# A change to a kernel

A Trainium2 kernel in raw Bass. Each change is traced through the code before it is run; then its result is given, and at the end why.

## The inputs

The reference program's inputs, by name, type and shape:

~~~text
x: float32 [32, 256, 256]
ctx_1024: float32 [32, 77, 256]
g_xattn: float32 [2]
g_ffn: float32 [2]
L0_xattn_Wq: float32 [256, 256]
L0_xattn_bq: float32 [256]
L0_xattn_Wkv: float32 [512, 256]
L0_xattn_bkv: float32 [512]
L0_xattn_Wo: float32 [256, 256]
L0_xattn_bo: float32 [256]
L0_ffn_w_freq_real: float32 [256, 256]
L0_ffn_w_freq_imag: float32 [256, 256]
L0_ffn_bias: float32 [256]
L1_xattn_wq: float32 [256, 256]
L1_xattn_wk: float32 [256, 256]
L1_xattn_wv: float32 [256, 256]
L1_xattn_wo: float32 [256, 256]
L1_xattn_rel_bias: float32 [32, 16]
L1_ffn_gate_w: float32 [8, 256]
L1_ffn_w_up: float32 [8, 512, 256]
L1_ffn_w_down: float32 [8, 256, 512]
L1_ffn_expert_bias: float32 [8]
~~~

## The kernel

This version passes the check below. Parts that the changes do not touch are left out, as marked.

~~~python
import math
from contextlib import ExitStack, contextmanager
import numpy as np
import concourse.bass as bass
from concourse import mybir
F32, F32R, BF16 = mybir.dt.float32, mybir.dt.float32r, mybir.dt.bfloat16
U32, I32 = mybir.dt.uint32, mybir.dt.int32
ALU, ACT, AX = mybir.AluOpType, mybir.ActivationFunctionType, mybir.AxisListType
P = 128
B, T, D = 32, 256, 256
S = 77
H, DH = 16, 16
G, HG = 2, 8
NC, NK = T // P, D // P
S0, S1 = 64, S - 64
NJ = HG // 2
MAIN, REST = HG * S0, HG * S1
KEYS = MAIN + REST
VW = DH + 1
GV = HG * VW
E, HID = 8, 512
NH = HID // P
TOK = B * T
PAIRS = B // 2
CAP = TOK + P
IDLE = E * CAP
NT = 2 * TOK // P + E
DEEP = 8
ROW = D + 1
EPS = 1e-5
LINE = T + S - 1
# ... lines 32 to 34 left out
    rp = np.abs(distance)
    exact = nb // 2
    ratio = np.log(np.maximum(rp, 1).astype(np.float32) / np.float32(exact))
    large = exact + (ratio / np.float32(math.log(most / exact)) * np.float32(nb - exact)).astype(np.int32)
    return (distance > 0) * nb + np.where(rp < exact, rp, np.minimum(large, nb - 1))
def constants():
    p = np.arange(P)
    ident = np.eye(P)
    head_of_dim = p[:, None] // DH == np.arange(HG)
# ... lines 44 to 51 stand in the diff
    hot[buckets(S - 1 - k), k] = 1
    a = 2 * np.pi * (np.outer(np.arange(D), np.arange(D)) % D) / D
    f = np.float32
    return {
        "c_ident": ident.astype(f), "c_head_of_dim": head_of_dim.astype(f), "c_head_of_rest": head_of_rest.astype(f),
        "c_expand": expand.astype(f), "c_before": before.astype(f), "c_hot": hot.astype(f),
        "c_cos": np.cos(a).astype(f), "c_sin": np.sin(a).astype(f),
    }
WQ0, WK0, WO0, WQ1, WK1, WO1, WF, WV0, WV1 = range(9)
WQ, WK, WO = (WQ0, WQ1), (WK0, WK1), (WO0, WO1)
def build(nc, a, out):
    acc = out
    sorted_rows = nc.dram_tensor("sorted_rows", [IDLE + P, ROW], F32, kind="Internal").ap()
    bias_line = nc.dram_tensor("bias_line", [H, LINE], F32, kind="Internal").ap()
# ... lines 66 to 68 left out
    def sbuf(ctx, name, shape, dt=F32):
        return ctx.enter_context(nc.sbuf_tensor(name, shape, dt))
    with keep:
        sems = {}
        def sem(name):
            if name not in sems:
                sems[name] = keep.enter_context(nc.semaphore(name))
            return sems[name]
        bank = [keep.enter_context(nc.psum_tensor(f"bank{i}", [P, 512], F32)) for i in range(5, 8)]
        sc = keep.enter_context(nc.psum_tensor("scores", [P, 5, 512], F32))
        bankA, bankB, bankC = bank
        ident = sbuf(keep, "ident", [P, P])
# ... lines 81 to 85 left out
        sb1 = lambda name, shape, dt=F32: sbuf(part1, name, shape, dt)
# ... lines 87 to 91 left out
        head_of_dim = sb1("head_of_dim", [P, HG])
        head_of_rest = sb1("head_of_rest", [P, HG])
        expand = sb1("expand", [P, KEYS], F32R)
        ident_b = sb1("ident_b", [P, P], BF16)
        ident_r = sb1("ident_r", [P, P], F32R)
# ... lines 97 to 105 left out
        table = sb1("table", [32, H])
        rows_each = sb1("rows_each", [P, NC])
        half_power = sb1("half_power", [P, NC])
        bias_hi = sb1("bias_hi", [P, G, NJ + 1, T], F32R)
        bias_lo = sb1("bias_lo", [P, G, NJ + 1, T], F32R)
        bias_t = sb1("bias_t", [P, NC, G, KEYS], BF16)
# ... lines 112 to 117 left out
        var = [sb1(f"var{u}", [P, NC]) for u in range(2)]
        rstd = [sb1(f"rstd{u}", [P, NC]) for u in range(2)]
        t_hi = [sb1(f"t_hi{u}", [P, NK, T], F32R) for u in range(2)]
        t_lo = [sb1(f"t_lo{u}", [P, NK, T], F32R) for u in range(2)]
        q_hi = [sb1(f"q_hi{u}", [P, G, T], F32R) for u in range(2)]
        q_lo = [sb1(f"q_lo{u}", [P, G, T], F32R) for u in range(2)]
        ctx = [sb1(f"ctx{u}", [P, NK, S]) for u in range(2)]
        c_hi = sb1("c_hi", [P, NK, 2, 2 * S0 + REST], F32R)
        c_lo = sb1("c_lo", [P, NK, 2, 2 * S0 + REST], F32R)
# ... lines 127 to 141 stand in the diff
        e1 = sb1("e1", [P, NC, E])
        score = sb1("score", [P, NC, E])
        biased = sb1("biased", [P, NC, E])
        top = sb1("top", [P, NC, E])
        top_i = sb1("top_i", [P, NC, E], U32)
        top_f = sb1("top_f", [P, NC, 2])
        hot = sb1("hot", [P, 2, NC, E])
        hot_s = sb1("hot_s", [P, 2, NC, E])
# ... lines 150 to 161 left out
        tiles_i = sb1("tiles_i", [P, E], I32)
        tiles_f = sb1("tiles_f", [P, E])
        until = sb1("until", [P, E])
        shift = sb1("shift", [P, E])
        step_of = sb1("step_of", [P, E])
        tile_no, rows_f, expert_f, past = (xn[0][:].rearrange("p c d -> p (c d)")[0:1, NT:2 * NT], xn[0][:].rearrange("p c d -> p (c d)")[0:1, 0:NT], xn[1][:].rearrange("p c d -> p (c d)")[0:1, 0:NT],
                                  xn[1][:].rearrange("p c d -> p (c d)")[0:1, NT:2 * NT])
        zero_rows = sb1("zero_rows", [P, ROW])
# ... lines 170 to 177 stand in the diff
                   (WQ1, "L1_xattn_wq"), (WK1, "L1_xattn_wk"), (WO1, "L1_xattn_wo"), (WV1, "L1_xattn_wv"))
        rflat = [r[:].rearrange("p j c d -> p (j c d)") for r in routed]
# ... lines 180 to 188 stand in the diff
        line_sb = vflat[0:H, 2600:2600 + LINE]
        bias_t_rest_f = vflat[:, 2048:2048 + NC * G * REST].rearrange("p (c g h s) -> p c g h s", c=NC, g=G, h=HG)
        bank_ht = (sc[:, 4], bankC[:])
        SMALL = 16 * 16
        TABLES = 16 * (2 + HG + 4 * NC)
        LINKS = 52
        TOKEN_BANKS = ((0, 0), (0, 1), (G, 0), (1, 0), (1, 1))
        def view(t, offset, dims, part0=0, parts=P):
            row = t[:].ap[0][0]
            return bass.AP(t, part0 * row + offset, [[row, parts], *dims])
# ... lines 199 to 206 left out
        ids = [sb2(f"ids{i}", [P, 1], U32) for i in range(DEEP)]
        xt_hi = [sb2(f"xt_hi{i}", [P, NK, P], F32R) for i in range(2)]
        xt_lo = [sb2(f"xt_lo{i}", [P, NK, P], F32R) for i in range(2)]
        relu = [sb2(f"relu{i}", [P, HID]) for i in range(2)]
        h = [sb2(f"h{i}", [P, HID]) for i in range(2)]
        ht_hi = [sb2(f"ht_hi{i}", [P, NH, P], F32R) for i in range(2)]
        ht_lo = [sb2(f"ht_lo{i}", [P, NH, P], F32R) for i in range(2)]
        y = [sb2(f"y{i}", [P, D]) for i in range(DEEP)]
# ... lines 215 to 221 stand in the diff
            return t[0] * per + (t[1] * per + more)
        def wait(engine, name, value):
            if not isinstance(value, int) or value > 0:
                engine.wait_ge(sem(name), value)
        def half(do, a, early, slots):
            def fill(slot):
                for stage, *args in slots.get(slot, ()):
                    do[stage](*args)
# ... lines 230 to 234 left out
            do["by_token"](*a, 2)
            do["join_max"](*a, 0)
            do["queries_low"](*a, 0)
            do["by_token"](*a, 3)
            do["by_token"](*a, 4)
            do["join_max"](*a, 1)
            if early:
                do["queries_low"](*a, 1)
# ... lines 243 to 259 stand in the diff
            do["sums"](*a, 0, 1)
            fill(8)
            do["sums"](*a, 1, 0)
            fill(9)
            do["sums"](*a, 1, 1)
            fill(10)
        def steps(*parts):
            return {n: [step for part in parts for step in part.get(n, ())] for n in range(1, 11)}
# ... lines 268 to 282 left out
        def part1_order(do, fori):
            every = ("queries", "by_token", "join_max", "queries_low", "turn_max", "by_key", "exp", "sums", "turn", "turn_low", "output",
                     "norm", "ffn", "gate", "choose", "columns", "weights", "places", "stats0", "spread", "weigh", "send", "split_ctx", "keys", "values",
# ... lines 286 to 291 left out
            def third_half(t, more):
                n = (t[0], t[1] + 1)
                half(do, (0, t, 1), False, steps(ffn_steps(1, t), spread_steps(1, 1, t), {
                    5: [("split_ctx", 0, n), ("split_ctx", 1, n)], 7: [("keys", 0, n)]} if more else {}))
            def fourth_half(t, more):
                n = (t[0], t[1] + 1)
                extra = (spread_steps(0, 0, n), {3: [("keys", 1, n)], 5: [("values", 0, n)], 7: [("values_rest", 0, n)]},
# ... lines 299 to 308 left out
            for l in range(2):
                do["keys"](l, start)
# ... lines 311 to 341 left out
        def in_order(fori, up, x_turn, down, h_turn):
            def step(k, j, end=None):
                if end is None or j + 1 < end:
                    up(k, j + 1)
                if end is None or j + 2 < end:
# ... lines 347 to 364 left out
        def _(sp):
            small = [
                (ident[:], a["c_ident"]), (head_of_dim[:], a["c_head_of_dim"]), (head_of_rest[:], a["c_head_of_rest"]),
# ... lines 368 to 379 left out
            with nc.allow_non_contiguous_dma(reason="two small biases"):
                for dst, src in small:
                    sp.dma_start(dst, src).then_inc(sem("small_in"), 16)
            sp.dma_start(fft_in[:, 0], a["c_cos"].rearrange("(k p) n -> p k n", p=P)).then_inc(sem("fft_in"), 16)
            sp.dma_start(fft_in[:, 1], a["c_sin"].rearrange("(k p) n -> p k n", p=P)).then_inc(sem("fft_in"), 16)
            sp.dma_start(fft_in[:, 2], a["L0_ffn_w_freq_real"].rearrange("(k p) n -> p k n", p=P)).then_inc(sem("fft_in"), 16)
            sp.dma_start(fft_in[:, 3], a["L0_ffn_w_freq_imag"].rearrange("(k p) n -> p k n", p=P)).then_inc(sem("fft_in"), 16)
            for w, name in WEIGHTS:
                sp.dma_start(w_raw[w], a[name].rearrange("(k p) n -> p k n", p=P)).then_inc(sem("w_in"), 16)
# ... lines 389 to 394 left out
            for e in range(2):
                sp.dma_start(bias_f[e * S0:(e + 1) * S0],
                             bass.AP(line, e * LINE, [[1, S0], [2 * LINE, G * NJ], [1, T]])).then_inc(sem("tab_in"), 16)
            for hh in range(HG):
                sp.dma_start(bias_rest_f[hh * S1:(hh + 1) * S1],
                             bass.AP(line, hh * LINE + S0, [[1, S1], [HG * LINE, G], [1, T]])).then_inc(sem("tab_in"), 16)
            for c in range(NC):
                for g in range(G):
                    start = g * HG * LINE + c * P
                    sp.dma_start(bias_t_f[:, c, g], bass.AP(line, start, [[1, P], [LINE, HG], [1, S0]])).then_inc(sem("tab_in"), 16)
                    sp.dma_start(bias_t_rest_f[:, c, g], bass.AP(line, start + S0, [[1, P], [LINE, HG], [1, S1]])).then_inc(sem("tab_in"), 16)
# ... lines 406 to 409 left out
            def loads(t):
                for u in range(2):
                    wait(sp, f"c_hi_ready{u}", num(t, 1, 0))
                    wait(sp, f"c_lo_ready{u}", num(t, 1, 0))
                    sp.dma_start(ctx[u][:], a["ctx_t"][bass.ds(num(t, 2, u), 1), :, :]
                                 .rearrange("b (k p) s -> p (b k) s", p=P)).then_inc(sem(f"ctx_in{u}"), 16)
            def load_x(u, t):
                wait(sp, f"x_added{u}", num(t, 3, 0))
                sp.dma_start(x[u][:], a["x_rows"][bass.ds(num(t, 2 * T, u * T), T), :]
                             .rearrange("(c p) d -> p c d", p=P)).then_inc(sem(f"x_in{u}"), 16)
            def store_x(u, t):
                sp.wait_ge(sem(f"x_added{u}"), num(t, 3, 3))
                sp.dma_start(acc[bass.ds(num(t, 2 * T, u * T), T), :].rearrange("(c p) d -> p c d", p=P), x_end[:])\
# ... lines 423 to 440 left out
            def load(k, j):
# ... lines 442 to 445 left out
                row = sp.value_load(tile_table[0:1, bass.ds(k * DEEP + j, 1)], min_val=0, max_val=IDLE)
                sp.dma_start(xe[j % DEEP][:], sorted_rows[bass.ds(row, P), :]).then_inc(sem(f"xe_in{j % DEEP}"), 16)
            for j in range(DEEP):
                load(0, j)
            with sp.Fori(0, NT // DEEP - 1) as k:
                for j in range(DEEP):
                    load(k, DEEP + j)
        @block.gpsimd
        def _(pool):
            pool.memset(half_power[:], -0.5).then_inc(sem("consts"), 1)
            pool.memset(rows_each[:], float(T)).then_inc(sem("consts"), 1)
# ... lines 457 to 463 stand in the diff
                      allow_small_or_imprecise_dtypes=True).then_inc(sem("consts"), 1)
            pool.iota(run[:], pattern=[[CAP, E]], base=0, channel_multiplier=0,
                      allow_small_or_imprecise_dtypes=True).then_inc(sem("consts"), 1)
            pool.iota(token_id[:], pattern=[[P, NC]], base=0, channel_multiplier=1,
                      allow_small_or_imprecise_dtypes=True).then_inc(sem("consts"), 1)
            pool.iota(tile_table[:, 0:NT], pattern=[[1, NT]], base=0, channel_multiplier=0).then_inc(sem("consts"), 1)
            pool.iota(own_row[:], pattern=[[0, 1]], base=0, channel_multiplier=1,
                      allow_small_or_imprecise_dtypes=True).then_inc(sem("consts"), 1)
# ... lines 472 to 479 left out
            for e in range(2):
                for l in range(2):
                    for u in range(2):
                        pool.memset(view(vb, (l * 2 + u) * G * NJ * GV + e * VW + DH,
                                         [[NJ * GV, G], [GV + 2 * VW, NJ], [1, 1]], e * S0, S0), 1.0).then_inc(sem("v_ones"), 1)
                pool.wait_ge(sem("v_ones"), 4 * (e + 1))
            pool.wait_ge(sem("small_in"), SMALL)
            for l in range(2):
                for u in range(2):
                    for g in range(G):
                        pool.tensor_copy(vr[:, l, u, g, :, DH], head_of_rest[0:REST, :]).then_inc(sem("v_ones"), 1)
            def split_ctx(u, t):
                pool.wait_ge(sem(f"c_hi_ready{u}"), num(t, 1, 1))
                pool.tensor_tensor(c_lo[:, :, u, 0:2 * S0].rearrange("p k (e s) -> p k e s", e=2),
                                  ctx[u][:, :, None, 0:S0].to_broadcast([P, NK, 2, S0]),
                                  c_hi[:, :, u, 0:2 * S0].rearrange("p k (e s) -> p k e s", e=2), ALU.subtract)
                pool.tensor_tensor(c_lo[:, :, u, 2 * S0:].rearrange("p k (h s) -> p k h s", h=HG),
                                  ctx[u][:, :, None, S0:S].to_broadcast([P, NK, HG, S1]),
                                  c_hi[:, :, u, 2 * S0:].rearrange("p k (h s) -> p k h s", h=HG), ALU.subtract)\
                   .then_inc(sem(f"c_lo_ready{u}"), 1)
            def pow_var(s, u, t):
                pool.wait_ge(sem(f"var_ready{u}"), num(t, 4, s + 1))
                pool.tensor_tensor(rstd[u][:], var[u][:], half_power[:], ALU.pow).then_inc(sem(f"rstd_ready{u}"), 1)
            def norm(s, u, t):
                if s < 2:
                    pool.wait_ge(sem(f"xn_ready{u}"), num(t, 4, s + 1))
                    pool.tensor_tensor(x[u][:], x[u][:], (bo_row, ffn_row)[s][:, None, :].to_broadcast([P, NC, D]), ALU.add)\
                        .then_inc(sem(f"x_biased{u}"), 1)
            def spread(l, u, t, n):
# ... lines 509 to 521 stand in the diff
                pool.wait_ge(sem(f"hot_ready{u}"), num(t, 1, 1))
                wait(pool, f"routed_ready{u}", num(t, 1, 0))
                wait(pool, f"scattered{u}", num(t, 64, 0))
                for j in range(2):
                    last = pool.tensor_tensor(hot_s[:, j], hot[:, j], score[:], ALU.mult)
                last.then_inc(sem(f"halved{u}"), 1)
                step = 1
                for width in (4, 2):
                    pool.wait_ge(sem(f"halved{u}"), num(t, 3, step))
# ... lines 531 to 550 left out
            pool.wait_ge(sem("consts"), 12)
# ... lines 552 to 574 left out
        def _(act):
            act.wait_ge(sem("small_in"), SMALL)
            act.activation(gates[:], gates[:], ACT.Tanh).then_inc(sem("gates_ready"), 1)
            act.activation(expand[:], expand_raw, ACT.Copy).then_inc(sem("small_copied"), 1)
            act.activation(ident_r[:], ident[:], ACT.Copy).then_inc(sem("small_copied"), 1)
            act.activation(ident_b[:], ident[:], ACT.Copy).then_inc(sem("small_copied"), 1)
            act.activation(before_b[:], before_f[:], ACT.Copy).then_inc(sem("small_copied"), 1)
            act.activation(wg_hi[:], wg_raw[:], ACT.Copy).then_inc(sem("small_copied"), 1)
            act.wait_ge(sem("w_in"), 16 * len(WEIGHTS))
            act.wait_ge(sem("gates_ready"), 1)
            for w, _name in WEIGHTS:
                scale = gates[:, WO.index(w):WO.index(w) + 1] if w in WO else 1.0
                act.activation(w_hi[:, w], w_raw[w], ACT.Copy, scale=scale).then_inc(sem("w_hi_ready"), 1)
            act.wait_ge(sem("wf_sum"), 1)
            act.activation(w_hi[:, WF], wf_full, ACT.Copy).then_inc(sem("w_hi_ready"), 1)
            act.wait_ge(sem("tab_in"), TABLES)
            act.activation(bias_hi[:, :, 0:NJ, :], bias_f[:].rearrange("p (g j) t -> p g j t", g=G), ACT.Copy).then_inc(sem("bias_hi_ready"), 1)
            act.activation(bias_hi[0:REST, :, NJ, :], bias_rest_f, ACT.Copy).then_inc(sem("bias_hi_ready"), 1)
            act.activation(bias_t[:, :, :, 0:MAIN], bias_t_f.rearrange("p c g h s -> p c g (h s)"), ACT.Copy).then_inc(sem("bias_t_ready"), 1)
            act.activation(bias_t[:, :, :, MAIN:KEYS], bias_t_rest_f.rearrange("p c g h s -> p c g (h s)"), ACT.Copy).then_inc(sem("bias_t_ready"), 1)
            act.wait_ge(sem("setup_vec"), 1)
            act.activation(mark_act[:], gates[:, 0:1], ACT.Copy).then_inc(sem("setup_act"), 1)
            def split_ctx(u, t):
                act.wait_ge(sem(f"ctx_in{u}"), num(t, 16, 16))
                if u == 0:
                    wait(act, "v_done1", num(t, 2, 0))
                act.activation(c_hi[:, :, u, 0:2 * S0].rearrange("p k (e s) -> p k e s", e=2),
                               ctx[u][:, :, None, 0:S0].to_broadcast([P, NK, 2, S0]), ACT.Copy)
                act.activation(c_hi[:, :, u, 2 * S0:].rearrange("p k (h s) -> p k h s", h=HG),
                               ctx[u][:, :, None, S0:S].to_broadcast([P, NK, HG, S1]), ACT.Copy).then_inc(sem(f"c_hi_ready{u}"), 1)
            def keys(l, t):
                act.wait_ge(sem(f"k_done{l}"), num(t, 1, 1))
                for u in range(2):
                    wait(act, f"kb_ready{l}{u}", num(t, 4, 0))
                for g in range(G):
                    last = act.activation(k_hi[:, l, g].rearrange("p u s -> p (u s)"), (bankA, bankC)[l][:, g * 2 * SP:(g + 1) * 2 * SP],
                                          ACT.Identity, bias=bk[:, l, g:g + 1])
                last.then_inc(sem(f"k_hi_ready{l}"), 1)
            def turn(name, u, t, more):
                act.wait_ge(sem(f"turned{u}"), num(t, len(TURNS), TURNS.index(name) + 1))
                act.activation(t_hi[u][:].rearrange("p k t -> p (k t)"), bankC[:], ACT.Copy).then_inc(sem(f"t_hi_ready{u}"), 1)
            def queries(u, t, l):
                act.wait_ge(sem(f"q_done{u}"), num(t, 2, l + 1))
# ... lines 618 to 633 stand in the diff
                        .then_inc(sem(f"exp_done{u}"), 1)
            def choose(u, t):
                act.wait_ge(sem(f"z_done{u}"), num(t, 1, 1))
                act.activation(es[u][:].rearrange("p c e -> p (c e)"), bankB[:, 0:NC * E], ACT.Exp, scale=-1.0)\
                    .then_inc(sem(f"es_ready{u}"), 1)
            def weigh(u, t):
                act.wait_ge(sem(f"weight_ready{u}"), num(t, 1, 1))
                wait(act, f"scattered{u}", num(t, 64, 0))
                for j in range(2):
                    for c in range(NC):
                        last = act.activation(routed[u][:, j, c, 0:D], xr[:, c, :], ACT.Copy, scale=weight[u][:, j, c:c + 1])
                last.then_inc(sem(f"routed_ready{u}"), 1)
            part1_order({"split_ctx": split_ctx, "keys": keys, "turn": turn, "queries": queries, "turn_max": turn_max,
                         "exp": exp, "choose": choose, "weigh": weigh}, act.Fori)
            for n in range(2 * E):
                act.wait_ge(sem(f"raw_in{n % 4}"), 16 * (n // 4 + 1))
                act.activation((up_hi, down_hi)[n % 2][:, n // 2], raw[n % 4][:], ACT.Copy).then_inc(sem("part_hi"), 1)
            def xt_part(k, j):
                act.wait_ge(sem("xe_used"), k * DEEP + (j + 1))
                act.activation(xt_hi[j % 2][:].rearrange("p k t -> p (k t)"), sc[:, j % 2, 0:D], ACT.Copy).then_inc(sem("xt_hi_ready"), 1)
            def up_part(k, j):
                act.wait_ge(sem("up_done"), k * DEEP + (j + 1))
                act.activation(relu[j % 2][:], sc[:, 2 + j % 2, :], ACT.Relu).then_inc(sem("relu_ready"), 1)
            def down_part(k, j):
# ... lines 658 to 660 left out
                act.activation(y[j % DEEP][:], (bankA, bankB)[j % 2][:, 0:D], ACT.Copy, scale=gates[:, 3:4]).then_inc(sem("y_ready"), 1)
            def ht_part(k, j):
                act.wait_ge(sem("ht_done"), k * DEEP + (j + 1))
                act.activation(ht_hi[j % 2][:].rearrange("p k t -> p (k t)"), bank_ht[j % 2], ACT.Copy).then_inc(sem("ht_hi_ready"), 1)
            in_order(act.Fori, up_part, xt_part, down_part, ht_part)
        @block.vector
        def _(dve):
# ... lines 668 to 672 left out
            dve.wait_ge(sem("fft_in"), 64)
            dve.tensor_scalar(fft_neg, fft_in[:, 3], -1.0, None, ALU.mult).then_inc(sem("fft_uv_out"), 1)
            dve.wait_ge(sem("fft_uv"), 1)
            dve.tensor_copy(fft_ut, sc[:, 0, :].rearrange("p (k n) -> p k n", k=NK)).then_inc(sem("fft_uv_out"), 1)
            dve.tensor_copy(fft_vt, sc[:, 1, :].rearrange("p (k n) -> p k n", k=NK)).then_inc(sem("fft_uv_out"), 1)
            dve.wait_ge(sem("line_done"), 1)
            dve.tensor_copy(line_sb, sc[0:H, 2, 0:LINE]).then_inc(sem("line_ready"), 1)
# ... lines 680 to 684 left out
            for n, (w, _name) in enumerate(WEIGHTS):
                dve.wait_ge(sem("w_hi_ready"), n + 1)
                scale = gates[:, WO.index(w):WO.index(w) + 1] if w in WO else 1.0
                last = dve.scalar_tensor_tensor(out=w_lo[:, w], in0=w_raw[w], scalar=scale, in1=w_hi[:, w],
# ... lines 689 to 693 left out
            dve.tensor_scalar(wf_full, sc[:, 4, :].rearrange("p (k n) -> p k n", k=NK), wf_gate[:, 0:1], None, ALU.mult)\
# ... lines 695 to 699 left out
            dve.tensor_tensor(bias_lo[:, :, 0:NJ, :], bias_f[:].rearrange("p (g j) t -> p g j t", g=G), bias_hi[:, :, 0:NJ, :], ALU.subtract)
            dve.tensor_tensor(bias_lo[0:REST, :, NJ, :], bias_rest_f, bias_hi[0:REST, :, NJ, :], ALU.subtract).then_inc(sem("bias_lo_ready"), 1)
            dve.wait_ge(sem("bias_t_ready"), 2)
            dve.wait_ge(sem("bias_lo_ready"), 1)
            dve.wait_ge(sem("consts"), 12)
            dve.tensor_copy(mark_dve[:], gates[:, 0:1]).then_inc(sem("setup_vec"), 1)
            dve.wait_ge(sem("v_ones"), 16)
            def keys(l, t):
# ... lines 708 to 713 left out
            def stats_of(s, u, t):
                rows = x_end if s == 3 else x[u]
                if s == 0:
                    dve.wait_ge(sem(f"x_in{u}"), num(t, 16, 16))
                for c in range(NC):
                    last = dve.bn_stats(stats[u][:, c], rows[:, c])
# ... lines 720 to 725 left out
            def norm(s, u, t):
                dve.wait_ge(sem(f"rstd_ready{u}"), num(t, 4, s + 1))
                if s == 3:
                    wait(dve, f"routed_ready{1 - u}", num(t, 1, u))
                rows, to = (x_end, xr) if s == 3 else (x[u], xn[u])
                for c in range(NC):
                    last = dve.tensor_scalar(to[:, c], rows[:, c], mv[u][:, c, 0:1], rstd[u][:, c:c + 1], ALU.subtract, ALU.mult)
# ... lines 733 to 737 left out
            def add_x(s, u, t):
# ... lines 739 to 741 left out
                else:
                    wait(dve, f"x_out{1 - u}", num(t, 16, 16 * u))
# ... lines 744 to 747 left out
            def values(u, t):
                dve.wait_ge(sem(f"v_done{u}"), num(t, 2, 1))
                for l in range(2):
                    for e in range(2):
                        dst = view(vb, (l * 2 + u) * G * NJ * GV + e * VW, [[NJ * GV, G], [GV + 2 * VW, NJ], [1, DH]], e * S0, S0)
                        pat = [[P, G], [2 * DH, NJ], [1, DH]]
                        src = view(bankA, l * D + e * DH, pat, e * S0, S0)
                        if l == 0:
                            last = dve.tensor_tensor(dst, src, view(bv_row, e * DH, pat, e * S0, S0), ALU.add)
                        else:
                            last = dve.tensor_copy(dst, src)
                last.then_inc(sem(f"v_ready{u}"), 1)
            def values_rest(u, t):
                dve.wait_ge(sem(f"v_done{u}"), num(t, 2, 2))
                wait(dve, f"v_ready{1 - u}", num(t, 2, 2 * u))
                link(dve.tensor_tensor(v_tmp[:], bankA[0:REST, 0:D], bv_row[0:REST, :], ALU.add), t)
                for g in range(G):
                    mask = head_of_rest[0:REST, :, None].to_broadcast([REST, HG, DH])
                    dve.tensor_tensor(vr[:, 0, u, g, :, 0:DH], v_tmp[:, g * P:(g + 1) * P].rearrange("p (h d) -> p h d", h=HG), mask, ALU.mult)
                    last = dve.tensor_tensor(vr[:, 1, u, g, :, 0:DH], bankA[0:REST, D + g * P:D + (g + 1) * P].rearrange("p (h d) -> p h d", h=HG), mask, ALU.mult)
                last.then_inc(sem(f"v_ready{u}"), 1)
            def queries_low(u, t, l, g):
                dve.wait_ge(sem(f"q_hi_ready{u}"), num(t, 2 * G, l * G + G))
                dve.scalar_tensor_tensor(
                    out=q_lo[u][:, g], in0=bankA[:, g * T:(g + 1) * T], scalar=bq[:, g:g + 1] if l == 0 else bk[:, 1, g:g + 1],
                    in1=q_hi[u][:, g], op0=ALU.add, op1=ALU.subtract).then_inc(sem(f"q_lo_ready{u}"), 1)
            def by_token(u, t, l, n):
# ... lines 775 to 789 stand in the diff
                o = sc[:, c, 0:H * VW].rearrange("p (h v) -> p h v", v=VW)
                dve.wait_ge(sem(f"pvc_done{u}"), num(t, 2 * NC, l * NC + c + 1))
                link(dve.reciprocal(rden[:, c], o[:, :, DH]), t)
                dve.tensor_tensor(xn[u][:, c].rearrange("p (h d) -> p h d", d=DH), o[:, :, 0:DH],
                                  rden[:, c, :, None].to_broadcast([P, H, DH]), ALU.mult).then_inc(sem(f"attn_ready{u}"), 1)
            def choose(u, t):
                dve.wait_ge(sem(f"es_ready{u}"), num(t, 1, 1))
                link(dve.tensor_scalar(e1[:], es[u][:], 1.0, None, ALU.add), t)
                wait(dve, f"weight_ready{1 - u}", num(t, 1, u))
# ... lines 799 to 808 left out
            def columns(u, t):
# ... lines 810 to 814 left out
                wait(dve, f"ranks_done{1 - u}", num(t, 1, u))
                dve.tensor_tensor(hot_sum[:], hot[:, 0], hot[:, 1], ALU.add).then_inc(sem(f"hot_ready{u}"), 1)
            def places(u, t):
# ... lines 818 to 828 left out
                wait(dve, f"scattered{u}", num(t, 64, 0))
# ... lines 830 to 837 left out
            part1_order({
                "keys": keys, "stats0": lambda u, t: stats_of(0, u, t), "norm": norm, "turn_low": turn_low,
# ... lines 840 to 877 left out
            def xt_part(k, j):
# ... lines 879 to 883 left out
                dve.tensor_tensor(xt_lo[j % 2][:].rearrange("p k t -> p (k t)"), sc[:, j % 2, 0:D],
                                  xt_hi[j % 2][:].rearrange("p k t -> p (k t)"), ALU.subtract).then_inc(sem("xt_lo_ready"), 1)
            def up_part(k, j):
                dve.wait_ge(sem("relu_ready"), k * DEEP + (j + 1))
                dve.scalar_tensor_tensor(out=h[j % 2][:], in0=sc[:, 2 + j % 2, :], scalar=0.0, in1=relu[j % 2][:], op0=ALU.max, op1=ALU.mult)\
# ... lines 889 to 895 left out
        def _(pe):
            def product(dst, pairs):
                for n, (w, m) in enumerate(pairs):
                    last = pe.matmul(dst, w, m, start=n == 0, stop=n == len(pairs) - 1)
                return last
            cos, sin, re, im = (fft_in[:, n] for n in range(4))
            pe.wait_ge(sem("fft_in"), 64)
            pe.wait_ge(sem("fft_uv_out"), 1)
            for m in range(NK):
                part = slice(m * P, (m + 1) * P)
                product(sc[:, 0, m * D:(m + 1) * D], [(w[:, k, part], f[:, k]) for w, f in ((re, cos), (im, sin)) for k in range(NK)])
                last = product(sc[:, 1, m * D:(m + 1) * D], [(w[:, k, part], f[:, k]) for w, f in ((re, sin), (fft_neg, cos)) for k in range(NK)])
            last.then_inc(sem("fft_uv"), 1)
            pe.wait_ge(sem("small_in"), SMALL)
            product(sc[0:H, 2, 0:LINE], [(table[:], hot_raw)]).then_inc(sem("line_done"), 1)
            pe.wait_ge(sem("fft_uv_out"), 3)
            for m in range(NK):
                part = slice(m * P, (m + 1) * P)
                last = product(sc[:, 4, m * D:(m + 1) * D], [(w[:, k, part], f[:, k]) for w, f in ((fft_ut, cos), (fft_vt, sin)) for k in range(NK)])
            last.then_inc(sem("fft_done"), 1)
            def keys(l, t):
# ... lines 917 to 919 left out
                if l == 0:
                    wait(pe, "q_lo_ready0", num(t, 2 * G, 0))
                for g in range(G):
                    part = slice(g * P, (g + 1) * P)
                    last = product((bankA, bankC)[l][:, g * 2 * SP:(g + 1) * 2 * SP],
                                   [(w[:, WK[l], k, part], m[:, k, :, S0:S0 + SP]) for k in range(NK)
                                    for w, m in passes(w_hi, w_lo, c_hi, c_lo)])
# ... lines 927 to 929 left out
            def values(u, t):
                if u == 0:
                    wait(pe, "q_lo_ready1", num(t, 2 * G, 0))
# ... lines 933 to 935 left out
                product(bankA[:], [(m[:, k, u, 0:P], w[:, WV0:WV0 + 2, k]) for k in range(NK)
                                   for m, w in passes(c_hi, c_lo, w_hi, w_lo)]).then_inc(sem(f"v_done{u}"), 1)
            def values_rest(u, t):
                pe.wait_ge(sem(f"v_ready{u}"), num(t, 2, 1))
                product(bankA[0:REST], [(m[:, k, u, P:P + REST], w[:, WV0:WV0 + 2, k]) for k in range(NK)
                                        for m, w in passes(c_hi, c_lo, w_hi, w_lo)]).then_inc(sem(f"v_done{u}"), 1)
            def turn(name, u, t, more):
# ... lines 943 to 950 left out
                rows = xr if name == "t3" else xn[u]
                for k in range(NK):
                    for c in range(NC):
                        last = pe.transpose(bankC[:, k * T + c * P:k * T + (c + 1) * P], rows[:, c, k * P:(k + 1) * P], ident[:])
# ... lines 955 to 958 left out
            def rows_by(name, u, w, t):
                turned(name, u, t)
                for c in range(NC):
                    part = slice(c * P, (c + 1) * P)
                    last = product(bankB[:, c * D:(c + 1) * D],
                                   [(m[:, k, part], n[:, w, k]) for k in range(NK) for m, n in passes(t_hi[u], t_lo[u], w_hi, w_lo)])
                last.then_inc(sem(f"o_done{u}"), 1)
            def output(l, u, t):
                if (u, l) == (0, 0):
                    wait(pe, "place_ready1", num(t, 1, 0))
# ... lines 969 to 973 left out
            def queries(u, t, l):
# ... lines 975 to 977 left out
                for g in range(G):
                    part = slice(g * P, (g + 1) * P)
                    last = product(bankA[:, g * T:(g + 1) * T],
                                   [(w[:, WQ[l], k, part], m[:, k]) for k in range(NK) for w, m in passes(w_hi, w_lo, t_hi[u], t_lo[u])])
                last.then_inc(sem(f"q_done{u}"), 1)
            def by_token(u, t, l, n):
                if n == 0:
                    pe.wait_ge(sem(f"kb_ready{l}{u}"), num(t, 4, 4))
                if n in (0, 2):
                    pe.wait_ge(sem(f"q_hi_ready{u}"), num(t, 2 * G, l * G + n // 2 + 1))
                if n < NC:
                    wait(pe, f"attn_ready{1 - u}", num(t, 2 * NC, (l + u) * NC + n + 1 - NC))
# ... lines 990 to 1018 stand in the diff
                    pe.wait_ge(sem(f"exp_done{u}"), num(t, 2 * (G + 1), (l + 1) * (G + 1)))
# ... lines 1020 to 1026 stand in the diff
                    last.then_inc(sem(f"pvc_done{u}"), 1)
            def gate(u, t):
                turned("t3", u, t)
                for c in range(NC):
                    part = slice(c * P, (c + 1) * P)
                    last = product(bankB[:, c * E:(c + 1) * E],
                                   [(m[:, k, part], n[:, k]) for k in range(NK) for m, n in passes(t_hi[u], t_lo[u], wg_hi, wg_lo)])
                last.then_inc(sem(f"z_done{u}"), 1)
            def places(u, t):
# ... lines 1036 to 1042 left out
            part1_order({
                "keys": keys, "keys_taken": keys_taken, "values": values, "values_rest": values_rest, "turn": turn, "output": output, "ffn": ffn,
                "queries": queries, "by_token": by_token, "turn_max": turn_max, "by_key": by_key, "sums": sums, "gate": gate,
# ... lines 1046 to 1051 left out
            def x_turn(k, j):
# ... lines 1053 to 1055 left out
                for n in range(NK):
                    last = pe.transpose(sc[:, j % 2, n * P:(n + 1) * P], xe[j % DEEP][:, n * P:(n + 1) * P], ident[:])
                last.then_inc(sem("xe_used"), 1)
            experts = {}
            def up(k, j):
# ... lines 1061 to 1063 left out
                product(sc[:, 2 + j % 2], [(m[:, n], w.rearrange("p e n -> p (e n)")[:, bass.ds(e * (NK * HID) + n * HID, HID)]) for n in range(NK)
                                           for m, w in passes(xt_hi[j % 2], xt_lo[j % 2], up_hi[:], up_lo[:])]).then_inc(sem("up_done"), 1)
            def h_turn(k, j):
# ... lines 1067 to 1069 left out
                for n in range(NH):
                    last = pe.transpose(bank_ht[j % 2][:, n * P:(n + 1) * P], h[j % 2][:, n * P:(n + 1) * P], ident[:])
                last.then_inc(sem("ht_done"), 1)
            def down(k, j):
# ... lines 1074 to 1078 left out
                product((bankA, bankB)[j % 2][:, 0:D], [(m[:, n], w.rearrange("p e n -> p (e n)")[:, bass.ds(e * (NH * D) + n * D, D)]) for n in range(NH)
                                                        for m, w in passes(ht_hi[j % 2], ht_lo[j % 2], down_hi[:], down_lo[:])]).then_inc(sem("down_done"), 1)
# ... lines 1081 to 1083 left out
def kernel(**inputs):
# ... lines 1085 to 1089 left out
    arrays["wq0_t"] = arrays.pop("L0_xattn_Wq").T
    arrays["wk0_t"] = kv[:D].T
    arrays["wv0_t"] = kv[D:].T
    arrays["wo0_t"] = arrays.pop("L0_xattn_Wo").T
    arrays["w_gate_t"] = arrays.pop("L1_ffn_gate_w").T
# ... lines 1095 to 1104 left out
    return result[:TOK].reshape(B, T, D)
~~~

## The check

Each version is built for the chip and then run in the instruction-level simulator with its race detector on. The run must end, and the outputs must be finite and agree with the reference within bounds. A version can fail by a data race, a semaphore race, a deadlock, NaN or inf, wrong values, a read of memory that it has not written, or a refusal by the build. The simulator fills memory that was never written with NaN and refuses most reads of bytes that still belong to an earlier tile.

## Change 1, to the kernel above

~~~diff
--- before.py
+++ after.py
@@ -44,8 +44,9 @@
     head_of_rest = p[:, None] // S1 == np.arange(HG)
     expand = np.zeros((P, KEYS))
     for h in range(HG):
-        expand[h, h * S0:(h + 1) * S0] = 1
-        expand[h, MAIN + h * S1:MAIN + (h + 1) * S1] = 1
+        row = 2 * DH * (h // 2) + h % 2
+        expand[row, h * S0:(h + 1) * S0] = 1
+        expand[row, MAIN + h * S1:MAIN + (h + 1) * S1] = 1
     before = p[:, None] < p[None, :]
     k = np.arange(LINE)
     hot = np.zeros((32, LINE))
@@ -127,15 +128,15 @@
         SP = S + 1
         k_hi = sb1("k_hi", [P, 2, G, 2, SP], F32R)
         k_lo = sb1("k_lo", [P, 2, G, 2, SP], F32R)
-        kb_hi = sb1("kb_hi", [P, 2, 2, G, KEYS], F32R)
-        kb_lo = sb1("kb_lo", [P, 2, 2, G, KEYS], F32R)
+        kb_hi = sb1("kb_hi", [P, 2, G, KEYS], F32R)
+        kb_lo = sb1("kb_lo", [P, 2, G, KEYS], F32R)
         vb = sb1("vb", [P, 2, 2, G * NJ * GV])
         vr = sb1("vr", [REST, 2, 2, G, HG, VW])
         v_tmp = sb1("v_tmp", [REST, D])
-        mx = [sb1(f"mx{u}", [P, NC, H]) for u in range(2)]
+        mx = [sb1(f"mx{u}", [P, NC, G, NJ, 2 * DH]) for u in range(2)]
         mx_rest = sb1("mx_rest", [P, NC, H])
         neg_mx = [sb1(f"neg_mx{u}", [P, G, T], F32R) for u in range(2)]
-        pr = [sb1(f"pr{u}", [P, G, NJ, T]) for u in range(2)]
+        pr = [sb1(f"pr{u}", [P, NJ, G, T]) for u in range(2)]
         pr_rest = [sb1(f"pr_rest{u}", [REST, G, T]) for u in range(2)]
         rden = sb1("rden", [P, NC, H])
         es = [sb1(f"es{u}", [P, NC, E]) for u in range(2)]
@@ -170,8 +171,8 @@
         wf_gate = sb1("wf_gate", [P, 1])
         mark_act = sb1("mark_act", [P, 1])
         mark_dve = sb1("mark_dve", [P, 1])
-        fft_in = pr[0][:].rearrange("p g j t -> p (g j t)").rearrange("p (n k d) -> p n k d", n=4, k=NK)
-        w_raw = {w: pr[1][:].rearrange("p g j t -> p (g j t)").rearrange("p (n k d) -> p n k d", n=4, k=NK)[:, n]
+        fft_in = pr[0][:].rearrange("p j g t -> p (j g t)").rearrange("p (n k d) -> p n k d", n=4, k=NK)
+        w_raw = {w: pr[1][:].rearrange("p j g t -> p (j g t)").rearrange("p (n k d) -> p n k d", n=4, k=NK)[:, n]
                  for n, w in enumerate((WQ0, WK0, WO0, WV0))}
         w_raw |= {w: t[:] for w, t in ((WQ1, x[0]), (WK1, x[1]), (WO1, xn[0]), (WV1, xn[1]))}
         WEIGHTS = ((WQ0, "wq0_t"), (WK0, "wk0_t"), (WO0, "wo0_t"), (WV0, "wv0_t"),
@@ -180,9 +181,9 @@
         fft_neg, fft_ut = (rflat[0][:, n * 512:(n + 1) * 512].rearrange("p (k d) -> p k d", k=NK) for n in range(2))
         fft_vt, wf_full = (rflat[1][:, n * 512:(n + 1) * 512].rearrange("p (k d) -> p k d", k=NK) for n in range(2))
         before_f = x_end[:, 0, 0:P]
-        bias_f = pr[0][:].rearrange("p g j t -> p (g j) t")
+        bias_f = pr[0][:].rearrange("p j g t -> p (j g) t")
         bias_rest_f = pr_rest[0][:]
-        bias_t_f = pr[1][:].rearrange("p g j t -> p (g j t)").rearrange("p (c g h s) -> p c g h s", c=NC, g=G, h=HG)
+        bias_t_f = pr[1][:].rearrange("p j g t -> p (j g t)").rearrange("p (c g h s) -> p c g h s", c=NC, g=G, h=HG)
         vflat = vb[:].rearrange("p l u n -> p (l u n)")
         expand_raw = vflat[:, 0:KEYS]
         hot_raw = vflat[0:32, 1280:1280 + LINE]
@@ -215,7 +216,7 @@
         def passes(hi_a, lo_a, hi_b, lo_b):
             return ((hi_a, hi_b), (lo_a, hi_b), (hi_a, lo_b))
         def cols(t, l, u, g, tile):
-            return t[:, l, u, g, tile * P:tile * P + (P if tile < NJ else REST)]
+            return t[:, u, g, tile * P:tile * P + (P if tile < NJ else REST)]
         def carrier(engine):
             engine.sem_inc(sem("carried"), 1)
         def num(t, per, more):
@@ -243,17 +244,15 @@
             fill(3)
             if not early:
                 do["queries_low"](*a, 1)
-            do["turn_max"](*a, 0)
+            do["turn_max"](*a)
             fill(4)
-            do["by_key"](*a, 0, range(0, 2))
-            do["turn_max"](*a, 1)
-            do["by_key"](*a, 0, range(2, NJ))
+            do["by_key"](*a, 0)
+            do["by_key"](*a, 1)
             do["exp"](*a, 0)
             fill(5)
-            do["by_key"](*a, 1, range(NJ))
+            do["exp"](*a, 1)
+            do["by_key"](*a, 2)
             fill(6)
-            do["exp"](*a, 1)
-            do["by_key"](*a, 2, ())
             do["exp"](*a, 2)
             fill(7)
             do["sums"](*a, 0, 0)
@@ -457,7 +456,7 @@
             pool.memset(bk[:, 1, :], 0.0).then_inc(sem("consts"), 1)
             pool.memset(ones_b[:], 1.0).then_inc(sem("consts"), 1)
             for u in range(2):
-                pool.memset(neg_mx[u][:].bitcast(F32), 0.0).then_inc(sem("consts"), 1)
+                pool.memset(mx[u][:], 0.0).then_inc(sem("consts"), 1)
             pool.iota(iota_e[:], pattern=[[1, E]], base=0, channel_multiplier=0,
                       allow_small_or_imprecise_dtypes=True).then_inc(sem("consts"), 1)
             pool.iota(first_row[:], pattern=[[CAP, E]], base=0, channel_multiplier=0,
@@ -509,13 +508,13 @@
                 if n == 0:
                     pool.wait_ge(sem(f"k_hi_ready{l}"), num(t, 1, 1))
                     pool.wait_ge(sem(f"k_lo_ready{l}"), num(t, 1, 1))
-                    wait(pool, f"sc_done{u}", num(t, 2 * (G + 1), (l - 1) * (G + 1)))
+                    wait(pool, f"sc_done{u}", num(t, 4, l * 2))
                 to, k = ((kb_hi, k_hi), (kb_lo, k_lo))[n % 2]
                 g = n // 2
                 mask = head_of_dim[:, :, None]
-                pool.tensor_tensor(to[:, l, u, g, 0:MAIN].rearrange("p (h s) -> p h s", h=HG),
+                pool.tensor_tensor(to[:, u, g, 0:MAIN].rearrange("p (h s) -> p h s", h=HG),
                                    k[:, l, g, u, None, 0:S0].to_broadcast([P, HG, S0]), mask.to_broadcast([P, HG, S0]), ALU.mult)
-                pool.tensor_tensor(to[:, l, u, g, MAIN:KEYS].rearrange("p (h s) -> p h s", h=HG),
+                pool.tensor_tensor(to[:, u, g, MAIN:KEYS].rearrange("p (h s) -> p h s", h=HG),
                                    k[:, l, g, u, None, S0:S].to_broadcast([P, HG, S1]), mask.to_broadcast([P, HG, S1]), ALU.mult)\
                     .then_inc(sem(f"kb_ready{l}{u}"), 1)
             def weights(u, t):
@@ -618,16 +617,16 @@
                 for g in range(G):
                     act.activation(q_hi[u][:, g], bankA[:, g * T:(g + 1) * T], ACT.Identity,
                                    bias=bq[:, g:g + 1] if l == 0 else bk[:, 1, g:g + 1]).then_inc(sem(f"q_hi_ready{u}"), 1)
-            def turn_max(u, t, l, g):
-                act.wait_ge(sem(f"mt_done{u}"), num(t, 2 * G, l * G + g + 1))
-                act.activation(neg_mx[u][0:HG, g], sc[0:HG, G * g, 0:T], ACT.Copy, scale=-1.0).then_inc(sem(f"neg_mx_ready{u}"), 1)
+            def turn_max(u, t, l):
+                act.wait_ge(sem(f"mt_done{u}"), num(t, 2, l + 1))
+                act.activation(neg_mx[u][:].rearrange("p g t -> p (g t)"), sc[:, 4, :], ACT.Copy, scale=-1.0).then_inc(sem(f"neg_mx_ready{u}"), 1)
             def exp(u, t, l, g):
                 scale = DH ** -0.5 if l == 0 else 1.0
                 if g == 0:
                     wait(act, f"pvc_done{u}", num(t, 2 * NC, l * NC))
-                act.wait_ge(sem(f"sc_done{u}"), num(t, 2 * (G + 1), l * (G + 1) + g + 1))
+                act.wait_ge(sem(f"sc_done{u}"), num(t, 4, l * 2 + g // G + 1))
                 if g < G:
-                    act.activation(pr[u][:, g].rearrange("p j t -> p (j t)"), sc[:, 2 * g:2 * g + 2, :].rearrange("p b n -> p (b n)"),
+                    act.activation(pr[u][:, 2 * g:2 * g + 2].rearrange("p j g t -> p (j g t)"), sc[:, 2 * g:2 * g + 2, :].rearrange("p b n -> p (b n)"),
                                    ACT.Exp, scale=scale).then_inc(sem(f"exp_done{u}"), 1)
                 else:
                     act.activation(pr_rest[u][:].rearrange("p g t -> p (g t)"), sc[0:REST, 4, :], ACT.Exp, scale=scale)\
@@ -775,15 +774,16 @@
                 dve.wait_ge(sem(f"m_done{u}"), num(t, 10, l * 5 + n + 1))
                 g, c = TOKEN_BANKS[n]
                 if g < G:
-                    dve.tensor_reduce(mx[u][:, c, g * HG:(g + 1) * HG], sc[:, NC * g + c, :].rearrange("p (h s) -> p h s", h=HG),
+                    dve.tensor_reduce(mx[u][:, c, g, :, 0:2], sc[:, NC * g + c, :].rearrange("p (i e s) -> p i e s", i=NJ, e=2),
                                       AX.X, ALU.max).then_inc(sem(f"m_read{u}"), 1)
                 else:
                     dve.tensor_reduce(mx_rest[:].rearrange("p c h -> p (c h)"), sc[:, 4, 0:NC * G * REST].rearrange("p (h s) -> p h s", s=S1),
                                       AX.X, ALU.max).then_inc(sem(f"m_read{u}"), 1)
             def join_max(u, t, l, g):
                 dve.wait_ge(sem(f"m_read{u}"), num(t, 10, l * 5 + (3, 5)[g]))
-                heads = slice(g * HG, (g + 1) * HG)
-                dve.tensor_tensor(mx[u][:, :, heads], mx[u][:, :, heads], mx_rest[:, :, heads], ALU.max).then_inc(sem(f"mx_ready{u}"), 1)
+                heads = mx[u][:, :, g, :, 0:2]
+                rest = mx_rest[:, :, g * HG:(g + 1) * HG].rearrange("p c (i e) -> p c i e", i=NJ)
+                dve.tensor_tensor(heads, heads, rest, ALU.max).then_inc(sem(f"mx_ready{u}"), 1)
             def sums(u, t, l, c, g):
                 if g == 0:
                     return
@@ -990,29 +990,43 @@
                 for g, c in (TOKEN_BANKS[n],) if n != 2 else [(g, c) for c in range(NC) for g in range(G)]:
                     b = c * G + g
                     dst, cut = (sc[:, NC * g + c], slice(0, MAIN)) if n != 2 else (sc[:, 4, b * REST:(b + 1) * REST], slice(MAIN, KEYS))
-                    pairs = [(q_hi[u][:, g, c * P:(c + 1) * P], kb_hi[:, l, u, g, cut])]
+                    pairs = [(q_hi[u][:, g, c * P:(c + 1) * P], kb_hi[:, u, g, cut])]
                     if l == 1:
                         pairs.append((ident_b[:], bias_t[:, c, g, cut]))
                     last = product(dst, pairs)
                 last.then_inc(sem(f"m_done{u}"), 1)
-            def turn_max(u, t, l, g):
-                pe.wait_ge(sem(f"mx_ready{u}"), num(t, 2 * G, l * G + g + 1))
-                for c in range(NC):
-                    last = pe.transpose(sc[0:HG, G * g, c * P:(c + 1) * P], mx[u][:, c, g * HG:(g + 1) * HG], ident[:])
+            def turn_max(u, t, l):
+                pe.wait_ge(sem(f"mx_ready{u}"), num(t, 2 * G, l * G + G))
+                for g in range(G):
+                    for c in range(NC):
+                        last = pe.transpose(sc[:, 4, g * T + c * P:g * T + (c + 1) * P], mx[u][:, c, g].rearrange("p i r -> p (i r)"), ident[:])
                 last.then_inc(sem(f"mt_done{u}"), 1)
-            def by_key(u, t, l, g, tiles):
+            def by_key(u, t, l, g):
+                if g == 0:
+                    pe.wait_ge(sem(f"neg_mx_ready{u}"), num(t, 2, l + 1))
                 if g < G:
-                    pe.wait_ge(sem(f"neg_mx_ready{u}"), num(t, 2 * G, l * G + g + 1))
                     pe.wait_ge(sem(f"q_lo_ready{u}"), num(t, 2 * G, l * G + g + 1))
-                for gg, j in [(g, j) for j in tiles] if g < G else [(n, NJ) for n in range(G)]:
-                    rows = P if j < NJ else REST
-                    dst = sc[:, 2 * gg + j // 2, (j % 2) * T:(j % 2 + 1) * T] if j < NJ else sc[0:REST, 4, gg * T:(gg + 1) * T]
-                    pairs = [(k_, q_[:, gg]) for k_, q_ in passes(cols(kb_hi, l, u, gg, j), cols(kb_lo, l, u, gg, j), q_hi[u], q_lo[u])]
-                    pairs.append((expand[:, j * P:j * P + rows], neg_mx[u][:, gg]))
-                    if l == 1:
-                        pairs += [(ident_r[0:rows, 0:rows], b_[0:rows, gg, j]) for b_ in (bias_hi, bias_lo)]
-                    last = product(dst, pairs)
-                if g == G or tiles[-1] == NJ - 1:
+                if l == 1 and g == 0:
+                    for j in range(NJ):
+                        for gg in range(G):
+                            for b_ in (bias_hi, bias_lo):
+                                pe.matmul(sc[:, j, gg * T:(gg + 1) * T], ident_r[:], b_[:, gg, j], start=gg == 0 and b_ is bias_hi, stop=False)
+                if g < G:
+                    for n in range(4):
+                        for j in range(NJ):
+                            rows, keys = slice(j * 2 * DH, (j + 1) * 2 * DH), slice(j * P, (j + 1) * P)
+                            k_, q_ = ((kb_hi[rows, u, g, keys], q_hi[u][rows, g]), (kb_lo[rows, u, g, keys], q_hi[u][rows, g]),
+                                      (kb_hi[rows, u, g, keys], q_lo[u][rows, g]), (expand[rows, keys], neg_mx[u][rows, g]))[n]
+                            last = pe.matmul(sc[:, j, g * T:(g + 1) * T], k_, q_, start=l == 0 and g == 0 and n == 0, stop=g == G - 1 and n == 3)
+                    if g == G - 1:
+                        last.then_inc(sem(f"sc_done{u}"), 1)
+                else:
+                    for gg in range(G):
+                        pairs = [(k_, q_[:, gg]) for k_, q_ in passes(cols(kb_hi, l, u, gg, NJ), cols(kb_lo, l, u, gg, NJ), q_hi[u], q_lo[u])]
+                        pairs.append((expand[:, MAIN:KEYS], neg_mx[u][:, gg]))
+                        if l == 1:
+                            pairs += [(ident_r[0:REST, 0:REST], b_[0:REST, gg, NJ]) for b_ in (bias_hi, bias_lo)]
+                        last = product(sc[0:REST, 4, gg * T:(gg + 1) * T], pairs)
                     last.then_inc(sem(f"sc_done{u}"), 1)
             def sums(u, t, l, c, g):
                 if (c, g) == (0, 0):
@@ -1020,7 +1034,7 @@
                     pe.wait_ge(sem(f"v_ready{u}"), num(t, 2, 2))
                 part = slice(c * P, (c + 1) * P)
                 first = ((l * 2 + u) * G + g) * NJ * GV
-                pairs = [(pr[u][:, g, j, part], vflat[:, first + j * GV:first + (j + 1) * GV]) for j in range(NJ)]
+                pairs = [(pr[u][:, j, g, part], vflat[:, first + j * GV:first + (j + 1) * GV]) for j in range(NJ)]
                 pairs.append((pr_rest[u][:, g, part], vr[:, l, u, g].rearrange("p h v -> p (h v)")))
                 last = product(sc[:, c, g * GV:(g + 1) * GV], pairs)
                 if g == G - 1:
~~~

### Trace

1. Hunks in order.
 - `constants`: `expand` row for head h moves from h to 32*(h//2)+h%2.
 - Declarations: `kb_hi`/`kb_lo` lose the l dimension, `mx` becomes [P,NC,G,NJ,32], `pr` becomes [P,NJ,G,T]. The alias views `fft_in`, `w_raw`, `bias_f` and `bias_t_f` are renamed.
 - `cols` drops l.
 - `half`: one `turn_max`; `by_key` 0, 1, then 2; `exp` moved.
 - Pool: memset of `mx` instead of `neg_mx`; `spread` waits `sc_done` at 4t+2l.
 - ACT: `turn_max` reads all of bank 4; `exp` waits and slices change.
 - DVE: `by_token` and `join_max` indices.
 - PE: `by_token`, `turn_max`, `by_key` (row tiles of 32, explicit start flags), `sums` index.

2. Head algebra. Keys tile j holds 128 keys, 64 each of heads 2j and 2j+1. `head_of_dim` puts their dims at partitions 32j to 32j+31, and `kb` is zero elsewhere in those key columns. Contracting over `slice(j*32,(j+1)*32)` therefore loses nothing. For j=0, rows 0 and 1 of `expand` carry heads 0 and 1; for j=3, rows 96 and 97 carry heads 6 and 7. Transposing `mx[u][:, c, g]` puts (i,r) on row 32i+r, with r=0,1 the two heads, so `neg_mx[rows, g]` meets its own `expand` rows. The rest matmul uses all 128 rows with the same row formula. The algebra agrees.

3. Can the 30 unused columns per i be NaN? `pool.memset(mx[u][:], 0.0)` writes all 512 floats of each `mx` and increments `consts` twice, as the removed memsets did, so the count of 12 stands. DVE passes `dve.wait_ge(sem("consts"), 12)` before its loop, so its writes follow the memset. PE gets there through `mx_ready`. `neg_mx` needs no memset now because ACT writes [P,512] from a fully transposed bank 4: four transposes at columns 0, 128, 256 and 384. `m_read` writes touch only `0:2`, leaving the zeros intact. No NaN source.

4. `mx` shapes. `tensor_reduce` output is [P,4,2] from [P,4,2,64]. `join_max` has [P,2,4,2] on both sides, with head = 2i+e in each. `join_max` 0 waits `m_read` 3, which covers banks (0,0), (0,1) and rest; `join_max` 1 waits 5. Values match.

5. Bank 4 timing. `turn_max` on PE waits `mx_ready` at 4t+2l+2, which is after the second `join_max`, itself after all five reductions, including the one reading `sc[:, 4, ...]`. So banks 0 to 4 are free of DVE readers. ACT waits `mt_done` at 2t+l+1, one increment per l, and raises `neg_mx_ready` once. PE's `by_key` 0 waits `neg_mx_ready` at 2t+l+1, so `by_key` 2 rewrites bank 4 only after ACT's read. Whether a stage filled at slot 4 uses bank 4 is in lines left out; the printed fills use bankA, bankB and bankC.

6. `has_written` flags. At l=0, g=0, n=0 each bank j receives start on columns 0:256 over 128 output partitions. As the Trainium skill's PSUM page states, that clears the whole 2 KiB bank on those quadrants. n=1..3 add. At g=1, n=0 columns 256:512 have clear bits and are overwritten, then accumulated. At l=1 the only start is bias_hi at gg=0: gg=0 lo adds, gg=1 hi finds clear bits and overwrites, lo adds. All eight row-tile matmuls per bank then add with start false. Does a second start wipe a partial sum? No: one start per bank per l.

7. Row tiles in one bank. The PSUM page warns that different row tiles must not access one bank together. In the inner loop j=0,1,2,3 write banks 0,1,2,3, and row tile j always goes to bank j; at the turn from g=0, n=3, j=3 to g=1, n=0, j=0 the banks are 3 and 0. The l=1 bias matmuls use all 128 rows, so they share row groups with every tile, and the last of them writes bank 3 while the first tile writes bank 0. The Trainium skill's TensorE page says matmuls start and complete in program order, and lists tile positions 0/32/64/96 as legal. Both operands of each matmul share the same 32 rows, and the output starts at partition 0. The closing fact is one row tile per bank.

8. `sc_done` counts. Increments occur at g=1 and g=2: two per l, four per t. `exp` waits 4t+2l+1 for g=0 and g=1, and 4t+2l+2 for g=2. For t=0, l=1 that is 3, 3, 4. `exp` still increments `exp_done` three times per l, so `sums`' 6t+3(l+1) holds.

9. `kb` reuse across l. Does Pool overwrite keys still being read? `spread(l,u,t)` waits 4t+2l: for l=1 the two increments of l=0, the second being after the last `kb` matmul (rest); for l=0 at t=1, value 4, all of t=0. `by_token` reads are earlier on PE. Does this stricter wait deadlock? `spread_steps(1, 1, t)` runs in the third half and needs (u=1,l=0), an earlier half. `spread_steps(0, 0, n)` in the fourth needs (u=0,l=1) at t, the third half. The first two halves' placement is left out. The printed half order leaves the needed half behind each time.

10. Order within a half. PE: `by_key` 0, 1, fill 5, `by_key` 2, fill 6. ACT: `exp` 0, fill 5, `exp` 1, fill 6, `exp` 2. `exp` 0 and 1 need only the first increment, issued before fill 5 on PE. `exp` 2 needs the second, issued before PE's fill 6. No ACT step stands in front of a fill that PE needs in order to reach it. `by_key` waits `q_lo_ready` for g=0, 1; both `queries_low` precede `turn_max`.

11. Reuse of `neg_mx` and banks. ACT rewrites `neg_mx[u]` at the next l after its own `exp` 2 waited for the rest `sc_done`, so PE is done reading. The next `by_token` follows `sums`, which waited for all three exps, so banks 2 to 4 are read out.

12. `pr` layout. `exp` g writes j=2g, 2g+1 from banks 2g, 2g+1, columns gg*T; `sums` reads `pr[u][:, j, g, part]`. Sizes and flat views are unchanged; `bias_f` still indexes eight flat slices. SBUF: the two `kb` shrink by 9,856 bytes each and the two `mx` grow by 1,920 bytes each, so space falls.

13. Weighing. No race, count error or uninitialised byte was met. The riskiest new access is the 32-row matmuls accumulating into banks 0 to 3, closed by `sc[:, j, ...]` with rows j*32 and a single start per bank. The remaining doubt is the builder's view of partition 96 operands and the left-out lines. The forecast is a pass.

Verdict before the run: it passes the check (chance of passing: 77 in 100).

### Result

The version passed the check. It also gave the right result on a Trainium2 chip.

## Why change 1 passed

A near version failed with a data race:

~~~text
PsumBankConflict: PSUM bank conflict (core 0): PE WRITE(scores) and the earlier Activation READ(scores) both use PSUM bank 7, partitions 0-31, and nothing orders them: the earlier instruction is Activation instruction #32 and engine PE is only synchronized with Activation instructions through #31.
Prior Instruction I-1081 : ACT Activation wait:S[mt_done0]>=1 out=[dt.float32r@neg_mx0_set:[[512, 128], [1, 256]]] in=[dt.float32@scores_set+2048:[[2560, 128], [1, 256]], 0, -1, 0] func=ActivationFunctionType.Copy  update:S[neg_mx_ready0]++1
[cut]
~~~

From that version to this one:

~~~diff
--- before.py
+++ after.py
@@ -245,6 +245,5 @@
             if not early:
                 do["queries_low"](*a, 1)
-            do["turn_max"](*a, 0)
-            do["turn_max"](*a, 1)
+            do["turn_max"](*a)
             fill(4)
             do["by_key"](*a, 0)
@@ -619,7 +618,7 @@
                     act.activation(q_hi[u][:, g], bankA[:, g * T:(g + 1) * T], ACT.Identity,
                                    bias=bq[:, g:g + 1] if l == 0 else bk[:, 1, g:g + 1]).then_inc(sem(f"q_hi_ready{u}"), 1)
-            def turn_max(u, t, l, g):
-                act.wait_ge(sem(f"mt_done{u}"), num(t, 2 * G, l * G + g + 1))
-                act.activation(neg_mx[u][:, g], sc[:, 4, g * T:(g + 1) * T], ACT.Copy, scale=-1.0).then_inc(sem(f"neg_mx_ready{u}"), 1)
+            def turn_max(u, t, l):
+                act.wait_ge(sem(f"mt_done{u}"), num(t, 2, l + 1))
+                act.activation(neg_mx[u][:].rearrange("p g t -> p (g t)"), sc[:, 4, :], ACT.Copy, scale=-1.0).then_inc(sem(f"neg_mx_ready{u}"), 1)
             def exp(u, t, l, g):
                 scale = DH ** -0.5 if l == 0 else 1.0
@@ -997,12 +996,14 @@
                     last = product(dst, pairs)
                 last.then_inc(sem(f"m_done{u}"), 1)
-            def turn_max(u, t, l, g):
-                pe.wait_ge(sem(f"mx_ready{u}"), num(t, 2 * G, l * G + g + 1))
-                for c in range(NC):
-                    last = pe.transpose(sc[:, 4, g * T + c * P:g * T + (c + 1) * P], mx[u][:, c, g].rearrange("p i r -> p (i r)"), ident[:])
+            def turn_max(u, t, l):
+                pe.wait_ge(sem(f"mx_ready{u}"), num(t, 2 * G, l * G + G))
+                for g in range(G):
+                    for c in range(NC):
+                        last = pe.transpose(sc[:, 4, g * T + c * P:g * T + (c + 1) * P], mx[u][:, c, g].rearrange("p i r -> p (i r)"), ident[:])
                 last.then_inc(sem(f"mt_done{u}"), 1)
             def by_key(u, t, l, g):
+                if g == 0:
+                    pe.wait_ge(sem(f"neg_mx_ready{u}"), num(t, 2, l + 1))
                 if g < G:
-                    pe.wait_ge(sem(f"neg_mx_ready{u}"), num(t, 2 * G, l * G + g + 1))
                     pe.wait_ge(sem(f"q_lo_ready{u}"), num(t, 2 * G, l * G + g + 1))
                 if l == 1 and g == 0:
~~~

The change was most exposed in bank 4. Both groups' maxima are now transposed into `sc[:, 4, ...]`, ACT reads them there, and `by_key` 2 later overwrites them.

In the printed version PE does all four transposes and only then raises `mt_done` once. ACT waits for that and reads the whole bank in one activation. The writes of `by_key` follow `pe.wait_ge(sem(f"neg_mx_ready{u}"), num(t, 2, l + 1))`.

The near version split this by group. Its ACT read, as the message prints it, waits `mt_done0>=1` and covers `scores` offset 2048 = 4*512, 256 columns: group 0's half of bank 4. PE's group 1 transposes go to columns 256 to 511 of that bank and wait only `mx_ready`, a DVE semaphore. The printed part of the message does not name the PE instruction, but by the code it is one of these transposes: `by_key` 0 in the near version waits `neg_mx_ready` for group 0, which orders everything after it behind this read. PE was synchronized with ACT only through #31; the read is #32.

The deciding rule comes from the message and the PSUM page: two engines on one bank and quadrant conflict even at disjoint columns. The kernel before the change also split by group, but used `sc[0:HG, G * g, ...]`, banks 0 and 2 of `scores`. Message bank 7 is bank 4 of `scores`, which is allocated after the three single banks: 3 + 4 = 7.

The trace in hindsight. Step 5 decided it: one `mt_done` per l, one ACT read, then PE's wait on `neg_mx_ready` before rewriting the bank. Step 13 put the greatest risk on the 32-row matmuls, while the near run shows the split of bank 4 between groups failing. Step 7's one-row-tile-per-bank reading stands, and the chip result agrees. Steps 5, 9 and 10 rested partly on left-out lines: the slot 4 fills, the body of `spread_steps`, the first two halves. The pass settles those doubts for the order and deadlock of this build. The space figures recount: 9,856 bytes saved per `kb` buffer, 1,920 added per `mx`.

To carry over. When a change gathers several transposes into one PSUM bank that another engine reads, check that no PE write to that bank and quadrant can start between the signal that releases the reader and the end of its read, even at other columns.
